# A change to a kernel

A Trainium2 kernel in raw Bass. Each change is traced through the code before it is run; then its result is given, and at the end why.

## The inputs

From the reference program:

~~~python
kernel_name = 'mk_prb_d1_jaxref_r8_0dc7c0'
_drawn_inputs = setup_inputs
def setup_inputs(seed: int=0):
    np.random.seed(seed)
    _w = jnp.asarray
    def _L0_attn_setup():
        import jax, jax.numpy as jnp
        import numpy as np
        HEADS = 16
        DIM_HEAD = 64
        RMS_EPS = 1e-12
        key = jax.random.key(seed)
        k1, k2, k3 = jax.random.split(key, 3)
        b, n, dim = (2, 256, 128)
        dim_inner = HEADS * DIM_HEAD
        x = jax.random.normal(k1, (b, n, dim), dtype=jnp.float32)
        gamma = jnp.ones((dim,), dtype=jnp.float32)
        w_qkv = jax.random.normal(k2, (dim, 3 * dim_inner), dtype=jnp.float32) * dim ** (-0.5)
        w_out = jax.random.normal(k3, (dim_inner, dim), dtype=jnp.float32) * dim_inner ** (-0.5)
        return {'x': x, 'gamma': gamma, 'w_qkv': w_qkv, 'w_out': w_out}
    _L0_attn_in = _L0_attn_setup()
    def _L0_ffn_setup():
        import jax, jax.numpy as jnp
        import numpy as np
        B, S, D, F, E = (2, 256, 128, 512, 8)
        LN_EPS = 1e-05
        def _layer_norm(x, gamma, beta):
            mu = jnp.mean(x, axis=-1, keepdims=True)
            var = jnp.mean(jnp.square(x - mu), axis=-1, keepdims=True)
            return (x - mu) * jax.lax.rsqrt(var + LN_EPS) * gamma + beta
        key = jax.random.key(seed)
        ks = jax.random.split(key, 8)
        def xavier(k, shape):
            fan_in, fan_out = (shape[-1], shape[-2])
            a = jnp.sqrt(6.0 / (fan_in + fan_out))
            return jax.random.uniform(k, shape, jnp.float32, -a, a)
        return {'tgt': jax.random.normal(ks[0], (B, S, D), jnp.float32), 'Wr': xavier(ks[1], (E, D)), 'br': jnp.zeros((E,), jnp.float32), 'W1': xavier(ks[2], (E, F, D)), 'b1': jnp.zeros((E, F), jnp.float32), 'W2': xavier(ks[3], (E, D, F)), 'b2': jnp.zeros((E, D), jnp.float32), 'gamma': jnp.ones((D,), jnp.float32), 'beta': jnp.zeros((D,), jnp.float32)}
    _L0_ffn_in = _L0_ffn_setup()
    _d = {'L0_attn_x': _L0_attn_in['x'], 'L0_attn_gamma': _L0_attn_in['gamma'], 'L0_attn_w_qkv': _L0_attn_in['w_qkv'], 'L0_attn_w_out': _L0_attn_in['w_out'], 'L0_ffn_Wr': _L0_ffn_in['Wr'], 'L0_ffn_br': _L0_ffn_in['br'], 'L0_ffn_W1': _L0_ffn_in['W1'], 'L0_ffn_b1': _L0_ffn_in['b1'], 'L0_ffn_W2': _L0_ffn_in['W2'], 'L0_ffn_b2': _L0_ffn_in['b2'], 'L0_ffn_gamma': _L0_ffn_in['gamma'], 'L0_ffn_beta': _L0_ffn_in['beta']}
    _x0 = _d['L0_attn_x']
    _d['L0_attn_x'] = jax.random.normal(jax.random.fold_in(jax.random.key(seed), 1), (4, 1024, 128), dtype=_x0.dtype)
    del _x0
    return _d
def setup_inputs(seed=0):
    import zlib
    import numpy as np
    out = dict(_drawn_inputs(seed))
    spreads = {'L0_attn_gamma': (1.0, 0.2),
     'L0_ffn_br': (0.0, 0.1),
     'L0_ffn_b1': (0.0, 0.1),
     'L0_ffn_b2': (0.0, 0.1),
     'L0_ffn_gamma': (1.0, 0.2),
     'L0_ffn_beta': (0.0, 0.1)}
    factors = {}
    for name, (base, spread) in spreads.items():
        noise = np.random.default_rng([zlib.crc32(name.encode()), seed]).standard_normal(out[name].shape)
        drawn = base * np.exp(spread * noise) if base else spread * noise
        out[name] = jnp.asarray(drawn.astype(out[name].dtype))
    for name, factor in factors.items():
        out[name] = (out[name] * factor).astype(out[name].dtype)
    return out
~~~

## The kernel

This version passes the check below. Parts that the changes do not touch are left out, as marked.

~~~python
from contextlib import ExitStack
import concourse.bass as bass
from concourse import mybir
ALU = mybir.AluOpType
ACT = mybir.ActivationFunctionType
AX_X = mybir.AxisListType.X
AX_XY = mybir.AxisListType.XY
F32 = mybir.dt.float32
F32R = mybir.dt.float32r
BF16 = mybir.dt.bfloat16
I32 = mybir.dt.int32
U32 = mybir.dt.uint32
P = 128
BANK = 512
LN_EPS = 1e-5
RMS_EPS = 1e-12
TINY = 1e-30
MASKED = -1e30
LOWEST = -3e38
def attention_and_experts(nc, x, attn_gamma, w_qkv, w_out, w_router, b_router,
                          w1, b1, w2, b2, ffn_gamma, ffn_beta, out):
    BATCH, SEQ, D = x.shape
    EXPERTS, FF, _ = w1.shape
    HEAD = 64
    HEADS = w_out.shape[0] // HEAD
    PAIRS = HEADS // 2
    TILES = SEQ // P
    ALL_TILES = BATCH * TILES
    GROUP = BANK // P
    FT = FF // P
    SCALE = float(HEAD) ** -0.5
    assert D == P and SEQ == 2 * BANK and FF == BANK and 2 * HEAD == P
    x_tiles = x.rearrange("b (t p) d -> p (b t) d", p=P)
    out_tiles = out.rearrange("b (t p) d -> p (b t) d", p=P)
    with ExitStack() as whole:
        def sb(ctx, name, shape, dt=F32):
            return ctx.enter_context(nc.sbuf_tensor(name, shape, dt))
        def ps(ctx, name, shape, dt=F32):
            return ctx.enter_context(nc.psum_tensor(name, shape, dt))
        def sem(name):
            return whole.enter_context(nc.semaphore(name))
        acc = sb(whole, "acc", [P, ALL_TILES, D])
# ... lines 43 to 74 left out
        CUT = [0, 12, ALL_TILES]
        REGIONS = len(CUT) - 1
        RT = [CUT[r + 1] - CUT[r] for r in range(REGIONS)]
        MOST = max(RT)
        REGION = [2 * n + EXPERTS - 1 for n in RT]
        FIRST_TILE = [sum(REGION[:r]) for r in range(REGIONS + 1)]
        SORTED = FIRST_TILE[REGIONS]
        ZERO_TILES = 6
        ZERO_CUT = [0, -(-REGION[0] // ZERO_TILES), SORTED // ZERO_TILES]
        assert SORTED % ZERO_TILES == 0
        sorted_x = nc.dram_tensor("sorted_x", [SORTED * P, D], F32).ap()
        sorted_y = nc.dram_tensor("sorted_y", [SORTED * P, D], F32).ap()
# ... lines 87 to 145 left out
        y_added = sem("y_added")
# ... lines 147 to 151 left out
        comb_step = sem("comb_step")
# ... lines 153 to 157 left out
        RESULTS = 3
        RSQRT_STEPS = 11
        def rsqrt_step(dve, n, v, y, t):
            if n == 0:
                return dve.tensor_scalar(t.bitcast(I32), v.bitcast(I32), 1, None, ALU.logical_shift_right)
            if n == 1:
                return dve.tensor_scalar(y.bitcast(I32), t.bitcast(I32), -1.0, float(0x5F3759DF), ALU.mult, ALU.add)
            if (n - 2) % 3 == 0:
                return dve.tensor_tensor(t, y, y, ALU.mult)
            if (n - 2) % 3 == 1:
                return dve.scalar_tensor_tensor(out=t, in0=t, scalar=-0.5, in1=v, op0=ALU.mult, op1=ALU.mult)
            return dve.scalar_tensor_tensor(out=y, in0=t, scalar=1.5, in1=y, op0=ALU.add, op1=ALU.mult)
        def qkv_weights(sp, hp):
            src = w_qkv.rearrange("d (s h c) -> d s h c", s=3, c=P)
            sp.dma_start(w_raw[:], src[:, :, bass.ds(hp, 1)].rearrange("d s h c -> d (s h) c")
                         ).then_inc(qkv_loaded, 16)
        def w_hi(act, hp):
            act.wait_ge(qkv_loaded, hp * 16 + 16)
            act.activation(wqk_hi[:], w_raw[:, 0:2], ACT.Copy).then_inc(wqk_hi_done, 1)
        def w_lo(dve, hp):
            dve.wait_ge(wqk_hi_done, hp + 1)
            dve.tensor_tensor(wqk_lo[:], w_raw[:, 0:2], wqk_hi[:].bitcast(F32),
                              ALU.subtract).then_inc(wqk_split, 1)
        with ExitStack() as ph1:
            LOAD = 3
            LOADS = [(a, min(a + LOAD, FIRST_TILE[r + 1]), r) for r in range(REGIONS)
# ... lines 184 to 188 left out
            def xn_of(t):
                return xn[:, t]
# ... lines 191 to 203 left out
            before = sb(ph1, "before", [P, EXPERTS, EXPERTS])
# ... lines 205 to 249 left out
            turned_rows = [tbank[:, 0:P], tbank[:, P:2 * P]]
            assert 3 * MOST * EXPERTS <= BANK
            per_batch = TILES // GROUP
            GROUPS0 = RT[0] // GROUP
            EARLY = 4
            ALL_GROUPS = ALL_TILES // GROUP
# ... lines 256 to 261 left out
            def tbank_counts(n, r):
                w = MOST * EXPERTS
                return tbank[:, (n + 1) * w:(n + 1) * w + RT[r] * EXPERTS].rearrange("p (t e) -> p t e", e=EXPERTS)
            def freed(u):
                return u // 4 + 1
            BESIDE = {}
            PAIR_AT = 34
            N_TURNED = ALL_GROUPS - EARLY
            def at_step(j, kind, *n):
                BESIDE.setdefault(j, []).append((kind, *n))
# ... lines 272 to 294 left out
            COPIES_AT = PAIR_AT + 16
# ... lines 296 to 300 left out
            SHIFT_AT = PAIR_AT + 34
            def expert_steps(eng, step):
                for j in range(SORTED + 3):
                    step(j, j, None)
            def has(j, i, tile):
                return i is not None or 0 <= j + tile < SORTED
            def expert_of(eng, tile):
                return eng.value_load(tile_expert[0:1, bass.ds(tile, 1)], min_val=0, max_val=EXPERTS - 1)
            def times(k, i, ring):
                return k // ring
            with nc.Block() as block:
                def lay_first_shift(sp):
                    sp.wait_ge(shift_turned, 1)
                    sp.dma_start(q_b0[0][HEAD:HEAD + 1, 0:BANK].bitcast(F32).rearrange("o (t p) -> o t p", p=P),
                                 shift[:, 0].bitcast(F32)).then_inc(shift_done[0], 16)
# ... lines 316 to 322 left out
                    def zero(r):
                        for i in range(ZERO_CUT[r], ZERO_CUT[r + 1]):
                            part = sorted_x[i * ZERO_TILES * P:(i + 1) * ZERO_TILES * P, :]
                            sp.dma_start(part.rearrange("(p a) d -> p (a d)", p=P), zeros[:]
                                         ).then_inc(zeroed[r], 16)
# ... lines 328 to 360 left out
                def _(pool):
# ... lines 362 to 411 left out
                    pool.wait_ge(beta_added, ALL_GROUPS)
                    pool.wait_ge(turned, len(units))
                    pool.wait_ge(nT_lowered, ALL_GROUPS)
                    for s in range(2):
# ... lines 416 to 419 left out
                def _(act):
# ... lines 421 to 428 left out
                    def normed(b):
                        act.wait_ge(xn_ready, (b + 1) * per_batch)
                        act.wait_ge(scale_ready, 1 if (b + 1) * TILES <= CUT[1] else 2)
                        for t in range(TILES):
                            ins = act.activation(nrm_parts[b % 2][:, t], xn_of(b * TILES + t), ACT.Copy,
                                                 scale=nscale[:, b * TILES + t:b * TILES + t + 1])
                        ins.then_inc(nrm_ready, 1)
# ... lines 436 to 457 left out
                    def exponentials(r):
                        act.wait_ge(exp_asked, r + 1)
                        act.activation(second[r][:], gap[r][:], ACT.Exp).then_inc(exp_done, 1)
                    act.wait_ge(small_loaded, 16 * 4)
                    for u in range(len(units)):
                        if units[u] == ("w1", 0):
                            normed(0)
# ... lines 465 to 520 left out
                    def rows_to_hi(j, k):
                        act.wait_ge(rows_turned, j + 1 + (LOAD + 1))
                        act.activation(rowsT_hi[:, k % 2], turned_rows[k % 2], ACT.Copy).then_inc(rows_hi, 1)
# ... lines 524 to 529 left out
                    def then(ins):
                        steps[0] += 1
                        ins.then_inc(dve_step, 1)
                        dve.wait_ge(dve_step, steps[0])
# ... lines 534 to 537 left out
                    def statistics(r):
                        for t in range(RT[r]):
                            if t == 0 or (CUT[r] + t) % TILES == 0:
                                dve.wait_ge(x_loaded[(CUT[r] + t) // TILES], 16)
                            ins = dve.bn_stats(stats[:, t], acc[:, CUT[r] + t])
                        then(ins)
                        for t in range(RT[r]):
                            ins = dve.bn_aggr(moments[:, t], stats[:, t])
                        then(ins)
# ... lines 547 to 567 left out
                    def lower(e):
                        u = at_unit[("w1", e)]
                        dve.wait_ge(act_read, w1_units.index(u) + 1)
                        dve.tensor_tensor(w1T_lo[:, e], bank[u % 4][:], w1T_hi[:, e].bitcast(F32),
                                          ALU.subtract).then_inc(bank_free[u % 4], 1)
# ... lines 573 to 622 left out
                    def experts_of(r):
                        n = REGION[r]
                        over = [P, n, EXPERTS]
                        dve.wait_ge(set_up, 6)
                        then(dve.tensor_tensor(past[:, 0:n], tile_no[:, 0:n].unsqueeze(2).broadcast_to(over),
                                               ends[r][:].unsqueeze(1).broadcast_to(over), ALU.is_ge))
                        then(dve.tensor_reduce(expert_f[:, 0:n], past[:, 0:n], AX_X, ALU.add))
                        dve.tensor_scalar(tile_expert[:, FIRST_TILE[r]:FIRST_TILE[r + 1]], expert_f[:, 0:n],
                                          float(EXPERTS - 1), None, ALU.min).then_inc((set_up, experts_known)[r], 1)
                    def weights_of(r):
                        toks = slice(CUT[r], CUT[r + 1])
                        dve.wait_ge(exp_done, r + 1)
                        then(dve.tensor_scalar(gap[r][:], second[r][:], 1.0, None, ALU.add))
                        then(dve.reciprocal(weights[:, 0, toks], gap[r][:]))
                        then(dve.tensor_tensor(weights[:, 1, toks], second[r][:], weights[:, 0, toks], ALU.mult))
# ... lines 638 to 655 left out
                    def rows_to_lo(j, k):
                        dve.wait_ge(rows_hi, j + 1)
                        dve.tensor_tensor(rowsT_lo[:, k % 2], turned_rows[k % 2], rowsT_hi[:, k % 2].bitcast(F32),
                                          ALU.subtract).then_inc(rows_split, 1)
# ... lines 660 to 714 left out
                def _(pe):
# ... lines 716 to 747 left out
                    def logits(g):
                        u = at_unit[("xn", g)]
                        r = 1 if g >= GROUPS0 else 0
                        pe.wait_ge(bank_free[u % 4], freed(u))
                        if g == GROUPS0:
                            pe.wait_ge(slots_ready, 1)
                        for q in range(GROUP):
                            ins = pe.matmul(lbank[:, g * GROUP + q - CUT[r]], xnT[:, g % 2, q * P:(q + 1) * P], wrT[:],
                                            start=True, stop=True)
                        ins.then_inc(logits_done, 1)
                    def count(r):
                        pe.wait_ge(chosen_ready, r + 1)
                        pe.matmul(tbank_counts(0, r), earlier[:], chosen[:, 0:RT[r]], start=True, stop=True)
                        pe.matmul(tbank_counts(1, r), ones[:], chosen[:, 0:RT[r]], start=True, stop=True).then_inc(counted, 1)
                    pe.wait_ge(small_loaded, 16 * 4)
                    pe.wait_ge(set_up, 5)
                    for u, (kind, n) in enumerate(units):
# ... lines 765 to 772 left out
                        if kind == "xn" and n in (GROUPS0 - 1, ALL_GROUPS - 1):
                            logits(n)
                    for u in range(len(units) - 4, len(units)):
                        pe.wait_ge(bank_free[u % 4], freed(u))
                    pe.wait_ge(set_up, 7)
# ... lines 778 to 780 left out
                    def turn_rows(j, k, i):
                        m, n = load_of[j]
                        if n == 0:
                            pe.wait_ge(rows_loaded[m % 2], m // 2 * 16 + 16)
                        pe.transpose(turned_rows[k % 2], rows[:, m % 2, n], ident[:]).then_inc(rows_turned, 1)
# ... lines 786 to 808 left out
                            pe.matmul(bank[k % 2][:], rowsT_hi[:, k % 2], w_hi, start=True, stop=False)
                            pe.matmul(bank[k % 2][:], rowsT_hi[:, k % 2], w_lo, start=False, stop=False)
                            pe.matmul(bank[k % 2][:], rowsT_lo[:, k % 2], w_hi, start=False,
                                      stop=True).then_inc(hidden_done, 1)
                        if has(j, i, -2):
                            pe.wait_ge(relu_done, j - 1)
                            pe.wait_ge(expert_copied, j - 3 + 4)
                            for f in range(FT):
                                ins = pe.matmul(obank[k % 2][:], hiddenT[:, (k - 2) % 2, f],
                                                w2T[:, bass.ds(e_out, 1), f].rearrange("p e d -> p (e d)"),
                                                start=(f == 0), stop=(f == FT - 1))
                            ins.then_inc(expert_out, 1)
                        for kind, *n in BESIDE.get(j, ()):
                            if kind == "turn":
                                g = n[0]
                                pe.wait_ge(nrm_scaled, 2 * (g - EARLY) + 2)
                                if g > EARLY:
                                    pe.wait_ge(spare_copied, g - EARLY)
                                for q in range(GROUP):
                                    ins = pe.transpose(spare[:, q * P:(q + 1) * P],
                                                       nrm_parts[g // 2 % 2][:, (g * GROUP + q) % TILES], ident[:])
                                ins.then_inc(spare_turned, 1)
                            elif kind == "project":
                                unit, w = n[0], n[0] // 2
                                cols = slice(unit % 2 * BANK, (unit % 2 + 1) * BANK)
                                if unit == 0:
                                    pe.wait_ge(nT_lowered, 2)
                                    pe.wait_ge(wqk_split, 1)
                                    pe.wait_ge(spare_copied, N_TURNED)
                                else:
                                    pe.wait_ge(lo_done, unit)
                                pe.matmul(spare[:], wqk_hi[:, w], nT_hi[:, cols], start=True, stop=False)
                                pe.matmul(spare[:], wqk_hi[:, w], nT_lo[:, cols], start=False, stop=False)
                                pe.matmul(spare[:], wqk_lo[:, w], nT_hi[:, cols], start=False,
                                          stop=True).then_inc(spare_turned, 1)
                            elif kind == "values":
                                if n[0] == 0:
                                    pe.wait_ge(lo_done, 4)
                                else:
                                    pe.wait_ge(v_done, 1)
                                for q in range(GROUP):
                                    t0 = (n[0] * GROUP + q) * P
                                    ins = pe.matmul(spare[:, q * P:(q + 1) * P], nT[:, t0:t0 + P], w_raw[:, 2],
                                                    start=True, stop=True)
                                ins.then_inc(spare_turned, 1)
                            elif kind == "max_scores":
                                m = n[0]
                                if m == 0:
                                    pe.wait_ge(v_done, 2)
                                    pe.wait_ge(copies_done, 64)
                                    pe.wait_ge(attn_consts, CONSTS0)
                                else:
                                    pe.wait_ge(max_taken, m)
                                w = (m + 1) * P
                                pe.matmul(spare[:, 0:w], q_a0[0][:, m * P:w], k_a0[0][:, 0:w], start=True, stop=False)
                                pe.matmul(spare[:, w - P:w], later[:], ident16[:], start=False,
                                          stop=True).then_inc(max_scores, 1)
                            elif kind == "shift":
                                pe.wait_ge(max_taken, GROUP)
                                pe.transpose(spare[0:GROUP, 0:P], row_max[:, 0, 0:GROUP],
                                             ident[:]).then_inc(spare_turned, 1)
                    expert_steps(pe, step)
        with ExitStack() as ph2:
            q_a = [q_a0, [sb(ph2, f"q_a1{s}", [P, SEQ], F32R) for s in range(2)]]
            k_a = [k_a0, [sb(ph2, f"k_a1{s}", [P, SEQ], F32R) for s in range(2)]]
            q_b = [[t[0:HEAD + 1, :] for t in q_b0],
                   [sb(ph2, f"q_b1{s}", [HEAD + 1, SEQ], F32R) for s in range(2)]]
            k_b = [[t[0:HEAD + 1, :] for t in k_b0],
                   [sb(ph2, f"k_b1{s}", [HEAD + 1, SEQ], F32R) for s in range(2)]]
            v_hi = [v_hi0, sb(ph2, "v_hi1", [P, TILES, 2, HEAD + 1], F32R)]
            v_lo = [v_lo0, sb(ph2, "v_lo1", [P, TILES, 2, HEAD], F32R)]
            RING = 6
            PROBS = 4
            probs = sb(ph2, "probs", [P, PROBS, BANK])
            p_hi = sb(ph2, "p_hi", [P, RING, BANK], F32R)
            p_lo = sb(ph2, "p_lo", [P, RING, BANK], F32R)
            raw = sb(ph2, "raw", [HEAD + 1, 2, 2, BANK])
            heads = sb(ph2, "heads", [P, SEQ])
            FOLD = 16
            den = sb(ph2, "den", [FOLD, 2, BANK // FOLD])
            inv = sb(ph2, "inv", [FOLD, 2, BANK // FOLD])
            scale = sb(ph2, "scale", [HEAD, 2, BANK])
            inv_rows = nc.dram_tensor("inv_rows", [2, BANK], F32).ap()
            wo = sb(ph2, "wo", [P, D])
            places = sb(ph2, "places", [P, 2 * GROUP], U32)
            two_y = sb(ph2, "two_y", [P, 2 * GROUP, D])
            x_row = sb(ph2, "x_row", [P, GROUP, D])
            gstat = sb(ph2, "gstat", [P, GROUP, 6])
            gmom = sb(ph2, "gmom", [P, GROUP, 2])
            gvar = sb(ph2, "gvar", [P, 3, GROUP])
            max_ps = ps(ph2, "max_ps", [P, 2, BANK])
            score_ps = [ps(ph2, f"score_ps{i}", [P, BANK]) for i in range(2)]
            head_ps = ps(ph2, "head_ps", [P, SEQ])
            misc_ps = [ps(ph2, f"misc_ps{i}", [P, BANK]) for i in range(2)]
            chunks = [(half, j, max(half * BANK, j * P))
                      for half, keys in ((0, (0, 3, 1, 2)), (1, (0, 7, 1, 6, 2, 5, 4, 3))) for j in keys]
            LAST = [3, 11]
            CH = len(chunks)
            DIAG = [q0 == j * P for _, j, q0 in chunks]
            WIDTH = [(half + 1) * BANK - q0 for half, _, q0 in chunks]
            LAG = 4
            CHAIN = [("fold", 5), ("invert", 8), ("store", 9), ("spread", 12), ("normalise", 16)]
            G = BATCH * 2
            ALL_HEADS = PAIRS * G
            ALL_PAIRS = PAIRS * BATCH
            max_parts = [(0, 0), (1, 1), (2, 0), (3, 1), (7, None), (6, None), (5, None), (4, None)]
            MAX_AT = [0, 1, 2, 3, 5, 7, 10, 11]
            FIRST_WIDE = {0: (4, 5), 1: (6,), 2: (7,)}
            FIRST_MAX_AT = [3, 4, 5, 6, 7, 8, 9, 10]
            PARTS = len(max_parts)
            BEFORE = [-1, -1, 0, 1, 3, 4, 5, 6]
            HALF_MAX = [3, PARTS - 1]
            assert CH % 2 == 0
            PROJECT_AT = [{1: 0, 2: 1, 3: 2, 5: 3, 6: 4, 10: 5}, {}]
            GATHER_AT = [(1, c) for c in (6, 7, 8, 9, 10, 11)] + [(2, c) for c in (1, 3, 5)]
            COMBINE = ([("centre", q) for q in range(GROUP)] + [("first", q) for q in range(GROUP)]
                       + [("second", q) for q in range(GROUP)] + [("stats", q) for q in range(GROUP)]
                       + [("moments", 0), ("variance", 0)] + [("rsqrt", n) for n in range(RSQRT_STEPS)]
                       + [("gamma", q) for q in range(GROUP)] + [("sum", q) for q in range(GROUP)])
            COMBINE_STEPS = len(COMBINE)
            COMBINE_AT = [(g, c) for g in (3, 4, 5, 6, 7) for c in (0, 1, 4, 6, 8, 9, 10, 11)][:COMBINE_STEPS]
            Y_AT = {11: 0, 22: 1}
            MISC_KINDS = ("project", "shift", "y")
            TAKEN_LATER = {"project_lo": "project", "add": "y"}
            def beside(at):
                g, c = at // CH, at % CH
                hp, r = g // G, g % G
                order = []
                if g < ALL_HEADS:
                    order.append(("score", g, c))
                if g == 0 and c in FIRST_WIDE:
                    order += [("max", 0, m) for m in FIRST_WIDE[c]]
                values = at >= LAG and (at - LAG) // CH < ALL_HEADS
                if values:
                    order.append(("pv", (at - LAG) // CH, (at - LAG) % CH))
                max_at = MAX_AT if g else FIRST_MAX_AT
                if g + 1 < ALL_HEADS and c in max_at:
                    order.append(("max", g + 1, max_at.index(c)))
                if values:
                    order.append(("pv_low", (at - LAG) // CH, (at - LAG) % CH))
                if c in PROJECT_AT[g % 2] and g // 2 + 1 < ALL_PAIRS:
                    order.append(("project", g // 2 + 1, PROJECT_AT[g % 2][c]))
                    order.append(("project_lo", *order[-1][1:]))
                p, since = (g - 2) // 2, (g % 2) * CH + c
                if 0 <= p < ALL_PAIRS - 1 and since in Y_AT:
                    order.append(("y", p, Y_AT[since]))
                    order.append(("add", p, Y_AT[since]))
                if g + 1 < ALL_HEADS and c == 8:
                    order.append(("shift", g + 1, 0))
                if g < ALL_HEADS and c == (0 if g else 2):
                    order.append(("shift", g, 1))
                for kind, lag in CHAIN:
                    if (at >= lag and (at - lag) // CH < ALL_HEADS and (at - lag) % CH in LAST
                            and at - lag != ALL_HEADS * CH - 1):
                        order.append((kind, (at - lag) // CH, LAST.index((at - lag) % CH)))
                if g < ALL_HEADS and (r, c) in GATHER_AT:
                    order.append(("gather", GATHER_AT.index((r, c)), hp))
                if g < ALL_HEADS and (r, c) in COMBINE_AT:
                    order.append(("combine", COMBINE_AT.index((r, c)), hp))
                if r == G - 3 and c == 10 and hp + 1 < PAIRS:
                    order.append(("weights", 0, hp + 1))
                return order
            def numbered(order):
                out_, place, n = [], {}, 0
                for o in order:
                    if o[0] in MISC_KINDS:
                        place[o] = n
                        out_.append((*o, n))
                        n += 1
                    elif o[0] in TAKEN_LATER:
                        out_.append((*o, place[(TAKEN_LATER[o[0]], *o[1:])]))
                    else:
                        out_.append((*o, None))
                return out_
            order = []
            for at in range(ALL_HEADS * CH + 2 * CH):
                order += beside(at)
            last, pair = ALL_HEADS - 1, ALL_PAIRS - 1
            order += [("y", pair, 0), ("add", pair, 0), ("broadcast", last, 1), ("invert_wide", last, 1),
                      ("normalise", last, 1), ("y", pair, 1), ("add", pair, 1)]
            order = numbered(order)
            misc_units = [o[:3] for o in order if o[0] in MISC_KINDS]
            def n_max(g, m):
                return g * PARTS + m
            def n_chunk(g, c):
                return g * CH + c
            def n_half(g, half):
                return g * 2 + half
            def n_y(p, n):
                return p * 2 + n
            def results_stored(eng):
                for n in range(RESULTS):
                    eng.wait_ge(expert_stored[n], 16 * (1 + len(range(n, SORTED, RESULTS))))
            with nc.Block() as block:
                @block.sync
                def _(sp):
                    def out_weights(hp):
                        sp.dma_start(wo[:], w_out[bass.ds(hp * P, P), :]).then_inc(wout_loaded, 16)
                    def fold_denominator(g, half):
                        sp.wait_ge(raw_out, n_half(g, half) + 1)
                        sp.dma_start(den[:, half], raw[HEAD:HEAD + 1, g % 2, half].rearrange("o (f n) -> o f n", f=FOLD)
                                     ).then_inc(den_folded[half], 16)
                    def store_inverse(g, half):
                        sp.wait_ge(inverted, n_half(g, half) + 1)
                        sp.dma_start(inv_rows[half].rearrange("(f n) -> f n", f=FOLD), inv[:, half]
                                     ).then_inc(inv_stored[half], 16)
                    def spread_inverse(g, half):
                        sp.wait_ge(inv_stored[half], 16 * g + 16)
                        sp.dma_start(scale[:, half], inv_rows[half].partition_broadcast(HEAD)
                                     ).then_inc(scale_spread[half], 16)
                    def copies(p):
                        i = p % 2
                        sp.wait_ge(hi_done, p * 8 + 8)
                        for s in range(2):
                            k_hi, q_hi = k_a[i][s][0:HEAD, :].bitcast(F32), q_a[i][s][0:HEAD, :].bitcast(F32)
                            sp.dma_start(k_a[i][s][HEAD:P, :].bitcast(F32), k_hi).then_inc(copies_done, 16)
                            sp.dma_start(q_b[i][s][0:HEAD, :].bitcast(F32), q_hi).then_inc(copies_done, 16)
                    out_weights(0)
                    def lay_shift(g, half):
                        sp.wait_ge(shift_turned, n_half(g, half) + 1)
                        row = q_b[g // 2 % 2][g % 2][HEAD:HEAD + 1, half * BANK:(half + 1) * BANK]
                        sp.dma_start(row.bitcast(F32).rearrange("o (t p) -> o t p", p=P),
                                     shift[:, half].bitcast(F32)).then_inc(shift_done[half], 16)
                    for kind, g, c, u in order:
                        if kind == "shift":
                            lay_shift(g, c)
                        elif kind == "project" and c == 3:
                            copies(g)
                        elif kind == "project" and c == 5 and g % BATCH == BATCH - 1 and g + 1 < ALL_PAIRS:
                            sp.wait_ge(misc_ready, u + 1)
                            qkv_weights(sp, g // BATCH + 1)
                        elif kind == "gather" and g == 0:
                            sp.wait_ge(group_taken, c + 1)
                            if c == 0:
                                results_stored(sp)
                            sp.dma_start(x_row[:], x_tiles[:, c * GROUP:(c + 1) * GROUP]).then_inc(x_again, 16)
                        elif kind == "fold":
                            fold_denominator(g, c)
                        elif kind == "store":
                            store_inverse(g, c)
                        elif kind == "spread":
                            spread_inverse(g, c)
                        elif kind == "y" and c == 1 and g % BATCH == BATCH - 1 and g + 1 < ALL_PAIRS:
                            sp.wait_ge(misc_ready, u + 1)
                            out_weights(g // BATCH + 1)
                    sp.wait_ge(comb_step, PAIRS * COMBINE_STEPS)
                    for p in range(BATCH):
                        for n in range(2):
# ... lines 1057 to 1071 left out
                            if c == 0 and n == 0:
                                results_stored(pool)
                            pool.sem_inc(waited, 1)
                            pool.indirect_dma_start(
                                two_y[:, n], None, sorted_y,
                                bass.IndirectOffsetOnAxis(ap=places[:, n:n + 1], axis=0)).then_inc(gathered, 16)
                        if kind == "score":
                            slot = n_chunk(g, c) % RING
                            pool.wait_ge(probs_ready, n_chunk(g, c) + 1 + 2)
                            w = WIDTH[c]
                            pool.tensor_tensor(p_lo[:, slot, 0:w], probs[:, n_chunk(g, c) % PROBS, 0:w],
                                               p_hi[:, slot, 0:w].bitcast(F32),
                                               ALU.subtract).then_inc(p_split, 1)
                @block.scalar
                def _(act):
                    act.sem_inc(probs_ready, 2)
                    def project(p, n, u):
                        i = p % 2
                        act.wait_ge(misc_ready, u + 1)
                        src = misc_ps[u % 2]
                        if n < 4:
                            dst, cols = (q_a, k_a)[n // 2][i], slice(n % 2 * BANK, (n % 2 + 1) * BANK)
                            for s in range(2):
                                act.activation(dst[s][0:HEAD, cols], src[s * HEAD:(s + 1) * HEAD, :],
                                               ACT.Copy).then_inc(hi_done, 1)
                        else:
                            t = (n - 4) * GROUP
                            act.activation(v_hi[i][:, t:t + GROUP, :, 0:HEAD],
                                           src[:].rearrange("p (t s c) -> p t s c", s=2, c=HEAD),
                                           ACT.Copy).then_inc(v_hi_done, 1)
                    def shifts(g, half, u):
                        act.wait_ge(misc_ready, u + 1)
                        act.activation(shift[:, half], misc_ps[u % 2][0:GROUP, 0:P], ACT.Copy,
                                       scale=-1.0).then_inc(shift_turned, 1)
                    for kind, g, c, u in order:
                        if kind == "score":
                            width = WIDTH[c]
                            act.wait_ge(scores_ready, n_chunk(g, c) + 1)
                            act.wait_ge(pv_done, n_chunk(g, c) + 1)
                            if n_chunk(g, c) >= PROBS:
                                act.wait_ge(p_split, n_chunk(g, c) - PROBS + 1)
                            for p, ring in ((probs, PROBS), (p_hi, RING)):
                                ins = act.activation(p[:, n_chunk(g, c) % ring, 0:width],
                                                     score_ps[n_chunk(g, c) % 2][:, 0:width], ACT.Exp,
                                                     scale=SCALE)
                            ins.then_inc(probs_ready, 1)
                        elif kind == "project":
                            project(g, c, u)
                        elif kind == "weights":
                            w_hi(act, c)
                        elif kind == "shift":
                            shifts(g, c, u)
                        elif kind == "pv_low" and c in LAST:
                            half = LAST.index(c)
                            cols = slice(half * BANK, (half + 1) * BANK)
                            act.wait_ge(pv_done, n_chunk(g, c) + 1 + RING)
                            if g >= 2:
                                act.wait_ge(normalised, n_half(g - 2, half) + 1)
                            act.activation(raw[:, g % 2, half], head_ps[0:HEAD + 1, cols],
                                           ACT.Copy).then_inc(raw_out, 1)
                @block.vector
                def _(dve):
                    def project(p, n, u):
                        i = p % 2
                        if n >= 4:
                            t = (n - 4) * GROUP
                            dve.wait_ge(v_hi_done, p * 2 + (n - 3))
                            dve.tensor_tensor(v_lo[i][:, t:t + GROUP],
                                              misc_ps[u % 2][:].rearrange("p (t s c) -> p t s c", s=2, c=HEAD),
                                              v_hi[i][:, t:t + GROUP, :, 0:HEAD].bitcast(F32),
                                              ALU.subtract).then_inc(v_done, 1)
                            return
                        cols = slice(n % 2 * BANK, (n % 2 + 1) * BANK)
                        src = misc_ps[u % 2]
                        for s in range(2):
                            dve.wait_ge(hi_done, p * 8 + (n * 2 + s + 1))
                            hi = (q_a, k_a)[n // 2][i][s][0:HEAD, cols].bitcast(F32)
                            lo = q_a[i][s][HEAD:P, cols] if n < 2 else k_b[i][s][0:HEAD, cols]
                            ins = dve.tensor_tensor(lo, src[s * HEAD:(s + 1) * HEAD, :], hi, ALU.subtract)
                        ins.then_inc(lo_done, 1)
                    def maximum(g, m):
                        t, bank = max_parts[m]
                        dve.wait_ge(max_scores, n_max(g, m) + 1)
                        if bank is None:
                            src, axes = max_ps[:, :, 0:(t + 1) * P // 2], AX_XY
                        else:
                            src, axes = max_ps[:, bank, 0:(t + 1) * P], AX_X
                        dve.tensor_reduce(row_max[:, g % 2, t:t + 1], src, axes, ALU.max).then_inc(max_taken, 1)
                    summed = [0]
                    added = [0]
                    def combine(hp, part):
                        step, q = COMBINE[part]
                        tile, one = hp * GROUP + q % GROUP, x_row[:, q % GROUP]
                        if part == 0:
                            dve.wait_ge(small2_loaded, 32)
                            dve.wait_ge(x_again, hp * 16 + 16)
                        dve.wait_ge(comb_step, hp * COMBINE_STEPS + part)
                        if step == "centre":
                            ins = dve.tensor_scalar(one, one, mean[:, tile:tile + 1], rstd[:, tile:tile + 1],
                                                    ALU.subtract, ALU.mult)
                        elif step in ("first", "second"):
                            n = 1 if step == "second" else 0
                            if n == 0 and q == 0:
                                dve.wait_ge(gathered, hp * (16 * 2 * GROUP) + 16 * 2 * GROUP)
                            ins = dve.scalar_tensor_tensor(out=one, in0=two_y[:, n * GROUP + q],
                                                           scalar=weights[:, n, tile:tile + 1], in1=one,
                                                           op0=ALU.mult, op1=ALU.add)
                        elif step == "stats":
                            ins = dve.bn_stats(gstat[:, q], one)
                        elif step == "moments":
                            for q in range(GROUP):
                                ins = dve.bn_aggr(gmom[:, q], gstat[:, q])
                        elif step == "variance":
                            ins = dve.tensor_scalar(gvar[:, 0], gmom[:, :, 1], LN_EPS, None, ALU.add)
                        elif step == "rsqrt":
                            ins = rsqrt_step(dve, q, gvar[:, 0], gvar[:, 1], gvar[:, 2])
                        elif step == "gamma":
                            ins = dve.scalar_tensor_tensor(out=one, in0=one, scalar=gmom[:, q, 0:1], in1=fgamma[:],
                                                           op0=ALU.subtract, op1=ALU.mult)
                        else:
                            if q == 0 and added[0]:
                                dve.wait_ge(y_added, added[0] + 2)
                            ins = dve.scalar_tensor_tensor(out=acc[:, tile], in0=one, scalar=gvar[:, 1, q:q + 1],
                                                           in1=acc[:, tile], op0=ALU.mult, op1=ALU.add)
                            summed[0] = hp * COMBINE_STEPS + part + 1
                        ins.then_inc(comb_step, 1)
                    def invert(g, half):
                        dve.wait_ge(den_folded[half], 16 * g + 16)
                        dve.reciprocal(inv[:, half], den[:, half]).then_inc(inverted, 1)
                    def normalise(g, half):
                        cols = slice(half * BANK, (half + 1) * BANK)
                        s = g % 2
                        if g == ALL_HEADS - 1 and half:
                            dve.wait_ge(wide_inverted, 1)
                        else:
                            dve.wait_ge(scale_spread[half], 16 * g + 16)
                        dve.tensor_tensor(heads[s * HEAD:(s + 1) * HEAD, cols], raw[0:HEAD, s, half], scale[:, half],
                                          ALU.mult).then_inc(normalised, 1)
                    def add_y(p, n, u):
                        tile0 = p % BATCH * TILES + n * GROUP
                        toks = slice(tile0, tile0 + GROUP)
                        dve.wait_ge(misc_ready, u + 1)
                        if summed[0]:
                            dve.wait_ge(comb_step, summed[0])
                        dve.tensor_tensor(acc[:, toks], misc_ps[u % 2][:].rearrange("p (t d) -> p t d", t=GROUP),
                                          acc[:, toks], ALU.add).then_inc(y_added, 1)
                        added[0] += 1
                    dve.sem_inc(pv_done, RING)
                    dve.sem_inc(y_added, 2)
                    for kind, g, c, u in order:
                        if kind == "max":
                            maximum(g, c)
                        elif kind == "project_lo":
                            project(g, c, u)
                        elif kind == "weights":
                            w_lo(dve, c)
                        elif kind == "invert":
                            invert(g, c)
                        elif kind == "invert_wide":
                            dve.wait_ge(den_broadcast, 1)
                            dve.reciprocal(scale[:, c], max_ps[0:HEAD, c]).then_inc(wide_inverted, 1)
                        elif kind == "normalise":
                            normalise(g, c)
                        elif kind == "add":
                            add_y(g, c, u)
                        elif kind == "gather" and g == 0:
                            dve.tensor_copy(places[:].rearrange("p (n q) -> p n q", n=2),
                                            slots[:, :, c * GROUP:(c + 1) * GROUP]).then_inc(group_taken, 1)
                        elif kind == "combine":
                            combine(c, g)
                @block.tensor
                def _(pe):
                    def misc_read(kind, g, n):
                        if kind == "project" and n < 4:
                            pe.wait_ge(lo_done, g * 4 + (n + 1))
                        elif kind == "project":
                            pe.wait_ge(v_done, g * 2 + (n - 3))
                        elif kind == "shift":
                            pe.wait_ge(shift_turned, n_half(g, n) + 1)
                        else:
                            pe.wait_ge(y_added, n_y(g, n) + 3)
                    def misc_bank(u):
                        if u >= 2:
                            misc_read(*misc_units[u - 2])
                        return misc_ps[u % 2]
                    def project(p, n, u):
                        toks = (p % BATCH) * SEQ
                        dst = misc_bank(u)
                        if n < 4:
                            w = n // 2
                            cols = slice(toks + n % 2 * BANK, toks + (n % 2 + 1) * BANK)
                            if n == 0 and p % BATCH == 0:
                                pe.wait_ge(wqk_split, p // BATCH + 1)
                            pe.matmul(dst[:], wqk_hi[:, w], nT_hi[:, cols], start=True, stop=False)
                            pe.matmul(dst[:], wqk_hi[:, w], nT_lo[:, cols], start=False, stop=False)
                            ins = pe.matmul(dst[:], wqk_lo[:, w], nT_hi[:, cols], start=False, stop=True)
                        else:
                            for q in range(GROUP):
                                t0 = toks + ((n - 4) * GROUP + q) * P
                                ins = pe.matmul(dst[:, q * P:(q + 1) * P], nT[:, t0:t0 + P], w_raw[:, 2],
                                                start=True, stop=True)
                        ins.then_inc(misc_ready, 1)
                    def max_scores_of(g, m):
                        i, s = g // 2 % 2, g % 2
                        t, bank = max_parts[m]
                        if m == 0 and s == 0:
                            pe.wait_ge(copies_done, g // 2 * 64 + 64)
                            pe.wait_ge(lo_done, g // 2 * 4 + 4)
                        if g or BEFORE[m] >= 0:
                            pe.wait_ge(max_taken, n_max(g, BEFORE[m]) + 1)
                        rows = q_a[i][s][:, t * P:(t + 1) * P]
                        for b in (0, 1) if bank is None else (bank,):
                            w = (t + 1) * P // 2 if bank is None else (t + 1) * P
                            k0 = b * w if bank is None else 0
                            last = bank is not None or b == 1
                            ins = pe.matmul(max_ps[:, b, 0:w], rows, k_a[i][s][:, k0:k0 + w],
                                            start=True, stop=not last)
                            if last:
                                ins = pe.matmul(max_ps[:, b, w - P:w], later[:], ident16[:], start=False, stop=True)
                        ins.then_inc(max_scores, 1)
                    def shifts(g, half, u):
                        dst = misc_bank(u)
                        pe.wait_ge(max_taken, n_max(g, HALF_MAX[half]) + 1)
                        pe.transpose(dst[0:GROUP, 0:P], row_max[:, g % 2, half * GROUP:(half + 1) * GROUP],
                                     ident[:]).then_inc(misc_ready, 1)
                    def score(g, c):
                        half, j, q0 = chunks[c]
                        i, s = g // 2 % 2, g % 2
                        dst = score_ps[(g * CH + c) % 2][:, 0:(half + 1) * BANK - q0]
                        keys, qs = slice(j * P, (j + 1) * P), slice(q0, (half + 1) * BANK)
                        pe.wait_ge(probs_ready, n_chunk(g, c) + 1)
                        if g == 2 and c == 0:
                            pe.wait_ge(attn_consts, CONSTS)
                        if j == 0:
                            pe.wait_ge(shift_done[half], 16 * g + 16)
                        pe.matmul(dst, k_a[i][s][:, keys], q_a[i][s][:, qs], start=True, stop=False)
                        ins = pe.matmul(dst, k_b[i][s][:, keys], q_b[i][s][:, qs], start=False, stop=not DIAG[c])
                        if DIAG[c]:
                            ins = pe.matmul(dst[:, 0:P], ident16[:], later[:], start=False, stop=True)
                        ins.then_inc(scores_ready, 1)
                    def values(g, c):
# ... lines 1313 to 1325 left out
                    def low_values(g, c):
                        half, j, q0 = chunks[c]
                        i, s = g // 2 % 2, g % 2
                        width = (half + 1) * BANK - q0
                        slot, cols = (g * CH + c) % RING, slice(q0, (half + 1) * BANK)
                        pe.wait_ge(p_split, n_chunk(g, c) + 1)
                        pe.matmul(head_ps[0:HEAD + 1, cols], v_hi[i][:, j, s], p_lo[:, slot, 0:width],
                                  start=False, stop=c in LAST).then_inc(pv_done, 1)
                    def project_out(p, n, u):
                        dst = misc_bank(u)
                        pe.wait_ge(normalised, n_half(2 * p + 1, n) + 1)
                        if p % BATCH == 0 and n == 0:
                            pe.wait_ge(wout_loaded, p // BATCH * 16 + 16)
                        for t in range(GROUP):
                            q0 = (n * GROUP + t) * P
                            ins = pe.matmul(dst[:, t * D:(t + 1) * D], heads[:, q0:q0 + P], wo[:],
                                            start=True, stop=True)
                        ins.then_inc(misc_ready, 1)
# ... lines 1344 to 1362 left out
_INS = ['L0_attn_x', 'L0_attn_gamma', 'L0_attn_w_qkv', 'L0_attn_w_out', 'L0_ffn_Wr', 'L0_ffn_br', 'L0_ffn_W1',
        'L0_ffn_b1', 'L0_ffn_W2', 'L0_ffn_b2', 'L0_ffn_gamma', 'L0_ffn_beta']
_OUTS = [((4, 1024, 128), 'float32')]
def kernel(**inputs):
# ... lines 1367 to 1372 left out
    for name in _INS:
        a = _np.ascontiguousarray(inputs[name])
        arrays[f"in_{name}_dram"] = a
        args.append(nc.dram_tensor(f"in_{name}_dram", a.shape, _mybir.dt.from_np(a.dtype), kind="ExternalInput").ap())
    for i, (shape, dtype) in enumerate(_OUTS):
        dt = _mybir.dt.from_np(_np.dtype(dtype))
        args.append(nc.dram_tensor(f"out_{i}_dram", shape, dt, kind="ExternalOutput").ap())
    attention_and_experts(nc, *args)
    r = _run(nc, [arrays], core_ids=[0])
    got = tuple(r.results[0][f"out_{i}_dram"] for i in range(len(_OUTS)))
    return got[0]
~~~

## The check

Each version is built for the chip and then run in the instruction-level simulator with its race detector on. The run must end, and the outputs must be finite and agree with the reference within bounds. A version can fail by a data race, a semaphore race, a deadlock, NaN or inf, wrong values, a read of memory that it has not written, or a refusal by the build. The simulator fills memory that was never written with NaN and refuses most reads of bytes that still belong to an earlier tile. The race detector takes semaphore waits and drains, with what follows from them, as order. Queue order serves between TensorE's matmuls and transposes, except in the row-tile case below; on another engine it does not order a compute instruction's write after an earlier compute instruction's read, whatever the distance. It also counts as data races, when nothing orders them, two engines on one PSUM bank and 32-partition quadrant, reads included; two matmuls from different row tiles of one tiling mode into one bank and quadrant; and two Pool instructions in which different Q7 cores both read or both write the same 16 partitions, the cores being counted from each operand's start partition. A wait on an engine's compute instruction covers its earlier compute instructions. Most reads of SBUF or PSUM bytes last written under another tensor's name are refused, padding included.

## Change 1, to the kernel above

~~~diff
--- before.py
+++ after.py
@@ -926,7 +926,10 @@
                        + [("moments", 0), ("variance", 0)] + [("rsqrt", n) for n in range(RSQRT_STEPS)]
                        + [("gamma", q) for q in range(GROUP)] + [("sum", q) for q in range(GROUP)])
             COMBINE_STEPS = len(COMBINE)
-            COMBINE_AT = [(g, c) for g in (3, 4, 5, 6, 7) for c in (0, 1, 4, 6, 8, 9, 10, 11)][:COMBINE_STEPS]
+            COMBINE_IN = {2: (6, 8, 11), 3: (0, 1, 2, 5, 6, 7, 8, 11), 4: (0, 4, 5, 6, 7, 10),
+                          5: (1, 4, 5, 6, 7, 8, 9, 11), 6: (0, 4, 5, 11), 7: (0, 1, 2, 4, 6, 8, 9, 11)}
+            COMBINE_AT = [(r, c) for r in sorted(COMBINE_IN) for c in COMBINE_IN[r]]
+            assert len(COMBINE_AT) == COMBINE_STEPS
             Y_AT = {11: 0, 22: 1}
             MISC_KINDS = ("project", "shift", "y")
             TAKEN_LATER = {"project_lo": "project", "add": "y"}
@@ -1189,7 +1192,7 @@
                             ins = dve.scalar_tensor_tensor(out=one, in0=one, scalar=gmom[:, q, 0:1], in1=fgamma[:],
                                                            op0=ALU.subtract, op1=ALU.mult)
                         else:
-                            if q == 0 and added[0]:
+                            if added[0]:
                                 dve.wait_ge(y_added, added[0] + 2)
                             ins = dve.scalar_tensor_tensor(out=acc[:, tile], in0=one, scalar=gvar[:, 1, q:q + 1],
                                                            in1=acc[:, tile], op0=ALU.mult, op1=ALU.add)
~~~

### Trace

1. Hunks.
   - Hunk 1 replaces the generated `COMBINE_AT` with `COMBINE_IN`, flattened by sorted r. It moves the DVE `combine` parts, which touch `x_row`, `two_y`, `gstat`, `gmom`, `gvar`, `acc` and `comb_step`, and adds a length assert.
   - Hunk 2 drops `q == 0` from the condition guarding `dve.wait_ge(y_added, added[0] + 2)` in the "sum" step.

2. Length. `COMBINE` has 4+4+4+4 (centre, first, second, stats), 1+1, 11 rsqrt, 4 gamma and 4 sum, which is 37. `COMBINE_IN` gives 3+8+6+8+4+8 = 37. The assert holds, and no (r, c) repeats, so `COMBINE_AT.index` visits each part once per hp, in ascending order. `comb_step` still gains 37 per hp and reaches 8·37 = 296, the value sp awaits at the end.

3. New places.
   - Parts 0-3 (centre) sit at (2,6), (2,8), (2,11), (3,0). Parts 4-7 (first) sit at (3,1), (3,2), (3,5), (3,6).
   - Parts 8-11 (second) take (3,7), (3,8), (3,11), (4,0).
   - Parts 33-36 (sum) take (7,6), (7,8), (7,9), (7,11), because r=7 holds parts 29-36.

4. Does part 0 run before `x_row` is loaded? Gather index 0 is at (1,6). There DVE's `tensor_copy` increments `group_taken`, and sp waits for `c + 1` and loads `x_row` on `x_again`. Part 0 at (2,6) waits `x_again` at hp·16+16, which is 16 for hp=0 and 128 for hp=7. The load belongs to an earlier place in the common order, so sp need not pass DVE's waiting place to issue it.

5. Does part 4 wait for gathers queued behind something DVE has yet to do? The eight row gathers occupy indices 1 to 8, the last at (2,5). Part 4 at (3,1) waits `gathered` at hp·128+128, and 8 DMAs of 16 give 128. Pool reaches (2,5) after p_lo work for earlier chunks, which needs `probs_ready` from chunks no later than the place it serves. The wait points backwards, so no cycle arises. Some of Pool's lines around the gather are left out and are not guessed at.

6. Is the reuse of `x_row` for the next hp still ordered? The last reader is part 36, now at (7,11), g = 8hp+7. The next overwrite waits `group_taken`, raised by a DVE copy at (1,6) of hp+1, which comes after part 36 in DVE's queue. A wait on an engine's compute instruction covers its earlier compute instructions, so the last read is covered. `places` is rewritten only after part 4's full `gathered` wait, so Pool's index reads are over.

7. Chain inside combine. Every part first waits `comb_step` at hp·37+part, so `gstat`, `gmom`, `gvar` and `x_row` dependences between neighbours each get a semaphore. The Trainium skill (VectorE, on DRAIN) says queue order does not make a same-engine read-after-write safe; these waits supply the order wherever the parts sit.

8. `acc` against `add_y`. `Y_AT` gives an add at c=11 of even g and at c=10 of odd g, from g=2. The old sums were at (7,1), (7,4), (7,6), (7,8), with no add between them. Now the add at (7,10) falls between part 35 at (7,9) and part 36 at (7,11). Can the two read-modify-writes overlap? For hp=5, g=47: p=22, p%4=2, n=1, tiles 20-23; part 36 has tile 5·4+3 = 23. The overlap is real.

9. Direction sum to add: part 35 sets `summed[0]` to hp·37+36 (221 for hp=5), and `add_y` waits `comb_step` for it. Direction add to sum: part 36 has q=3, which the old guard would have skipped. The new `if added[0]:` waits `y_added >= added[0] + 2`. At g=47 the adds issued number 46: two per pair for p=0..22. The wait is for 48, and 2+46 = 48 is exactly what the semaphore reaches. This closes the hazard.

10. Could those waits hang or race? Only DVE increments `y_added` and `comb_step` in the printed lines, and each awaited value comes from DVE instructions already issued. At hp=0 the parts at r=7 see `added[0]` = 5 before (7,10) and 6 after, waits of 7 and 8. PE's waits on `y_added` keep their values, as the adds did not move.

11. Tail: hp=7's part 36 is at g=63, c=11. The final pair's adds follow and wait for `comb_step` 296. Sp waits for 296 before the output section, whose remaining lines are partly left out; neither total changed.

12. Same-place order. `beside` appends add, shift and CHAIN before combine, so a combine at c=11 of even r, such as (6,11) gamma, follows an add on misc PSUM. Combine touches only SBUF, so no bank meets another engine.

13. Weighing: no fault was found. The riskiest new access is part 36's read-modify-write of `acc` just after the (7,10) add, closed by the widened `y_added` wait. The forecast is a pass, with residual doubt from Pool lines out of sight.

Verdict before the run: it passes the check (chance of passing: 94 in 100).

### Result

The version passed the check. It also gave the right result on a Trainium2 chip.

## Why change 1 passed

A near version failed with a data race:

~~~text
RaceCondition: Single-core race (core 0)
READ(acc) without proper synchronization with prior op WRITE(acc) which is DVE instruction #1590, but this READ is only synchronized with DVE instructions through #1589.
Prior Instruction I-20816 : DVE TensorTensor wait:S[comb_step]>=221 out=[dt.float32@acc_set+2560:[[4096, 128], [1, 512]]] in=[dt.float32@misc_ps1_set:[[512, 128], [1, 512]], dt.float32@acc_set+2560:[[4096, 128], [1, 512]]] op=AluOpType.add  update:S[y_added]++1
[cut]
~~~

From that version to this one:

~~~diff
--- before.py
+++ after.py
@@ -1193,5 +1193,5 @@
                                                            op0=ALU.subtract, op1=ALU.mult)
                         else:
-                            if q == 0 and added[0]:
+                            if added[0]:
                                 dve.wait_ge(y_added, added[0] + 2)
                             ins = dve.scalar_tensor_tensor(out=acc[:, tile], in0=one, scalar=gvar[:, 1, q:q + 1],
~~~

The new `COMBINE_IN` puts the four sums at (7,6), (7,8), (7,9) and (7,11). `Y_AT = {11: 0, 22: 1}` puts an `add_y` at c=10 of every odd head from g=3. The add therefore falls between parts 35 and 36, and both read and write `acc`.

The near version kept `if q == 0 and added[0]:`, so part 36 (q=3) waited only for `comb_step` >= hp·37+36. For hp=5 that is 221, which covers part 35 but not the add queued after it. Part 33's earlier `y_added` wait was for 45+2 = 47, one short of this add.

The message fits. The prior write is the add with `comb_step`>=221 at `acc_set+2560`, tile 20, so it covers tiles 20 to 23. Part 36 of hp=5 reads tile 5·4+3 = 23. The reader is likely that part, synchronised through #1589, with the add as #1590.

In the passing version `if added[0]:` makes part 36 wait for 46+2 = 48, the value the add produces. The old places (7,1), (7,4), (7,6), (7,8) had no add between them, so the wait at q=0 was enough there.

The deciding rule comes from the message, and the Trainium skill's VectorE page agrees: queue order on VectorE does not make a read after a write safe. The near version on a chip: not run.

The trace in hindsight. The forecast was right. Steps 8 and 9 decided it: they found the add between parts 35 and 36, the shared tile 23 at hp=5, and the wait for 48 that closes it. The message confirms that pair's wait of 221 and its tiles.
Step 12 is false in "such as (6,11) gamma": (6,11) is the last entry of r=6, part 28, the final `rsqrt` step; gamma is parts 29 to 32, at (7,0), (7,1), (7,2) and (7,4). The conclusion of that step does not depend on it.
Step 5 rested partly on left-out Pool lines. The pass settles that doubt for this version.

To carry over. When steps of an in-order VectorE chain are moved to new places, list every other instruction on the same buffer that now falls between two of them, and check that the next step that conflicts with it on the same bytes has a wait that covers it (such as one on that instruction's own semaphore at the count it produces) or an explicit drain, not only a wait on a count of the chain raised before it.
